# A change to a kernel

A Trainium2 kernel in raw Bass. Each change is traced through the code before it is run; then its result is given, and at the end why.

## The inputs

The reference program's inputs, by name, type and shape:

~~~text
x: float32 [8, 256, 128]
ctx_1024: float32 [8, 64, 128]
L0_attn_W_Q: float32 [16, 64, 128]
L0_attn_W_K: float32 [16, 64, 128]
L0_attn_W_V: float32 [16, 64, 128]
L0_attn_W_O: float32 [16, 128, 64]
L0_xattn_Wq: float32 [128, 128]
L0_xattn_bq: float32 [128]
L0_xattn_Wk: float32 [128, 128]
L0_xattn_bk: float32 [128]
L0_xattn_Wv: float32 [128, 128]
L0_xattn_bv: float32 [128]
L0_xattn_Wo: float32 [128, 128]
L0_xattn_bo: float32 [128]
L0_ffn_router_w: float32 [128, 14]
L0_ffn_rms_w: float32 [14, 128]
L0_ffn_w1: float32 [14, 128, 256]
L0_ffn_w2: float32 [14, 256, 128]
L0_ffn_rms_w_s: float32 [2, 128]
L0_ffn_w1_s: float32 [2, 128, 256]
L0_ffn_w2_s: float32 [2, 256, 128]
L1_attn_W_q: float32 [512, 128]
L1_attn_W_k: float32 [512, 128]
L1_attn_W_v: float32 [128, 128]
L1_attn_W_alpha_w: float32 [512, 128]
L1_attn_W_alpha_b: float32 [512]
L1_attn_W_o: float32 [128, 128]
L1_xattn_Wq: float32 [128, 128]
L1_ffn_router_w: float32 [64, 128]
L1_ffn_e_bias: float32 [64]
L1_ffn_Wg: float32 [64, 128, 64]
L1_ffn_Wu: float32 [64, 128, 64]
L1_ffn_Wd: float32 [64, 64, 128]
L1_ffn_SWg: float32 [128, 128]
L1_ffn_SWu: float32 [128, 128]
L1_ffn_SWd: float32 [128, 128]
~~~

## The kernel

This version passes the check below. Parts that the changes do not touch are left out, as marked.

~~~python
import math
from contextlib import ExitStack
import numpy as np
import concourse.bass as bass
from concourse import mybir
from concourse.alu_op_type import AluOpType as ALU
ACT = mybir.ActivationFunctionType
AX = mybir.AxisListType
F32 = mybir.dt.float32
F32R = mybir.dt.float32r
I32 = mybir.dt.int32
U32 = mybir.dt.uint32
F16 = mybir.dt.float16
ds = bass.ds
B, S, D = 8, 256, 128
N = B * S
T = N // 128
SC = 64
CH = 512
# ... lines 20 to 23 left out
E0, E0R, HID = 16, 14, 256
H1 = 8
E1, I1, K1 = 64, 64, 8
NT = (2 * N + E0R * 127) // 128
# ... lines 28 to 30 left out
ROUND = 12582912.0
LN_EPS, RMS_EPS, EPS = 1e-5, 1.1920929e-07, 1e-8
BIG = 1e30
# ... lines 34 to 41 stand in the diff
        "sh_g": ("u_ready", B * PAIRS),
        "sh_u": ("vo_ready", B * PAIRS // 2),
        "sh_sg": ("u_hi", B * PAIRS),
# ... lines 45 to 49 left out
        "hs_ready": ("s_ready", B * PAIRS + 1),
        "ht_ready": ("fold", 4),
        "xt_done": ("pt_done", B * PAIRS + 3),
        "ht_done": ("masked", 4 * (B * PAIRS + 1)),
# ... lines 54 to 60 stand in the diff
        "xs_out": ("raw_in0", B * SPLITS // 4 * 16),
        "we_in": ("raw_in1", B * SPLITS // 4 * 16),
        "decay_out": ("split_out0", B * SPLITS // 4 * 16),
        "coef_out": ("split_out1", B * SPLITS // 4 * 16),
        "te_done": ("acc_free", B + 2),
        "tok_done": ("halves", 1),
# ... lines 67 to 71 left out
        "shared_added": ("bo_added", 4),
        "ya_in0": ("xg_in0", (NT + 3) // RING * 16),
        "ya_in1": ("xg_in1", (NT + 2) // RING * 16),
# ... lines 75 to 81 stand in the diff
        "f_mask": ("z_out", B * PAIRS // 2 + 3),
        "ys_out1": ("w_vo_in", 32),
# ... lines 84 to 86 left out
    def sem(name):
        name = COUNTS_ON[name][0] if name in COUNTS_ON else name
        if name not in sems:
            sems[name] = ctx.enter_context(nc.semaphore(name))
        return sems[name]
    def on(name, n):
        return COUNTS_ON[name][1] + n
    def sb(name, shape, dt=F32, scope=ctx):
        return scope.enter_context(nc.sbuf_tensor(name, shape, dt))
    with ctx:
        PS = ctx.enter_context(nc.psum_tensor("PS", [128, 8 * CH], F32))
        def bank(n, w=CH, k=1):
            return PS[:, n * CH:n * CH + (k - 1) * CH + w]
        Xp = sb("Xp", [128, (B + 1) * S])
# ... lines 101 to 104 left out
        blockones = sb("blockones", [128, 128])
# ... lines 106 to 119 left out
        neghalf = sb("neghalf", [128, T])
        ctxT = sb("ctxT", [128, B * SC])
        halfones = sb("halfones", [128, 2])
        wx = sb("wx", [128, 4, 128])
        bq = sb("bq", [128, 1])
        brow = sb("brow", [128, 3 * 128])
# ... lines 126 to 133 stand in the diff
        onesr = sb("onesr", [128, 128], F32R)
        wo1 = sb("wo1", [128, 128])
# ... lines 136 to 159 left out
        sa = ExitStack()
        Mh = sb("Mh", [128, H0 * 128], F32R, sa)
        Ml = sb("Ml", [128, H0 * 128], F32R, sa)
        wv = sb("wv", [128, H0 * DH], F32, sa)
        wvh = sb("wvh", [128, H0 * DH], F32R, sa)
        wvl = sb("wvl", [128, H0 * DH], F32R, sa)
        wo = sb("wo", [128, PAIRS, 128], F32, sa)
        xall = sb("xall", [128, (B + 1) * S], F32, sa)
        xh = [sb(f"xh{k}", [128, S], F32R, sa) for k in range(2)]
        xl = [sb(f"xl{k}", [128, S], F32R, sa) for k in range(2)]
        V = sb("V", [128, 2, H0 * DH], F32, sa)
        ZT = sb("ZT", [128, 2, S], F32, sa)
        P = sb("P", [128, 4, 768], F32, sa)
        PT = sb("PT", [128, 2, 2, 384], F32, sa)
        Uh = sb("Uh", [128, CH], F32R, sa)
        Ul = sb("Ul", [128, CH], F32R, sa)
        mn = sb("mn", [128, 2, 4], F32, sa)
        ls = sb("ls", [128, 2, 4], F32, sa)
        rl = sb("rl", [128, 2, 4], F32, sa)
# ... lines 179 to 195 stand in the diff
        RQ = sb("RQ", [128, N], F32, sbs)
        Q = sb("Q", [128, N], F32, sbs)
        SQ = sb("SQ", [128, N], F32, sbs)
        sbs.close()
        sc = ExitStack()
        XS = sb("XS", [128, T, 128], F32, sc)
        XTs = sb("XTs", [128, N], F32, sc)
        Hf = sb("Hf", [128, 4, CH], F32, sc)
        OT = sb("OT", [128, N], F32, sc)
        WS0 = sb("WSh", [128, E0 - E0R, 2 * HID], F32, sc)
        W1E = sb("W1E", [128, E0R * HID], F32, sc)
        W2E = sb("W2E", [128, E0R * HID], F32, sc)
# ... lines 208 to 339 left out
        xrows = nc.dram_tensor("xrows", (N, 128), F32, kind="Internal").ap()
# ... lines 341 to 346 left out
        def scores(par, q):
            r, h = q // 2, q % 2
            c = (2 * par + r) * CH + h * (128 if r == 0 else 256)
# ... lines 350 to 355 stand in the diff
            return brow[:, n * 128:n * 128 + 128].rearrange("p (o d) -> p o d", o=1).to_broadcast([128, w, 128])
        def cols(start, n):
            return slice(start, start + n) if isinstance(start, int) else ds(start, n)
# ... lines 359 to 364 stand in the diff
            return range(4 * c, 4 * c + 4)
        def turn(n, c):
            return NC_ * n + c + (B - NC_ if n > 2 else 0)
        def ln_stats(dve, n, c, src=None):
            for t in tiles(c):
                dve.bn_stats(st[:, t, :], src(t) if src else X[:, t, :]).then_inc(sem("ln_st"), 1)
# ... lines 371 to 383 left out
        def ln_factors(pool, n, c):
            cc, k = slice(2 * c, 2 * c + 2) if n == 2 else slice(4 * c, 4 * c + 4), turn(n, c)
            pool.wait_ge(sem("ln_mv"), k + 1)
            pool.tensor_tensor(rs[:, cc], ms[:, cc], neghalf[:, cc], ALU.pow).then_inc(sem("ln_factor"), 1)
            pool.wait_ge(sem("ln_factor"), 2 * k + 1)
            pool.tensor_tensor(nb[:, cc], nm[:, cc], rs[:, cc], ALU.mult).then_inc(sem("ln_factor"), 1)
        def ln_norm(act, n, c, src=None):
            act.wait_ge(sem("ln_factor"), 2 * turn(n, c) + 2)
            for t in tiles(c):
                act.activation(X[:, t, :], src(t) if src else X[:, t, :], ACT.Identity, scale=rs[:, t:t + 1],
                               bias=nb[:, t:t + 1]).then_inc(sem("ln_x"), 1)
        def ln_transpose(pe, n, c):
            for t in tiles(c):
                pe.wait_ge(sem("ln_x"), T * n + t + 1)
                last = pe.transpose(ln_bank(n, c)[:, t % 4 * 128:t % 4 * 128 + 128], X[:, t, :], ident[:, :])
            last.then_inc(sem("ln_T"), 1)
        def ln_bank(n, c):
            return bank(4 + c if n == 3 and c < 2 else c)
        def ln_hi(act, n, c):
            act.wait_ge(sem("ln_T"), turn(n, c) + 1)
            act.activation(XTh[:, c * CH:c * CH + CH], ln_bank(n, c), ACT.Copy).then_inc(sem("ln_hi"), 1)
        def ln_lo(dve, n, c):
            dve.wait_ge(sem("ln_hi"), turn(n, c) + 1)
            dve.tensor_tensor(XTl[:, c * CH:c * CH + CH], ln_bank(n, c), XTh[:, c * CH:c * CH + CH].bitcast(F32),
                              ALU.subtract).then_inc(sem("ln_lo"), 1)
# ... lines 409 to 430 left out
        def in_turn(first, second, behind):
            for c in range(NC_ + behind):
                if c < NC_:
                    first(c)
                if c >= behind:
                    second(c - behind)
        @block.sync
# ... lines 438 to 450 stand in the diff
                              ("ebias", ebias), ("wsh", wsh)):
                sp.dma_start(dst[tuple([slice(None)] * len(dst.shape))], a[name]).then_inc(sem("l1_in"), 16)
            flat = lambda x, e: x[cols(e, 1), :, :].rearrange("o p n -> p (o n)")
# ... lines 454 to 476 left out
            sp.wait_ge(sem("acc_free"), B + 2)
            for s in range(2):
                sp.wait_ge(sem(f"split_out{s}"), B // 2 * SPLITS // 2 * 16)
            sp.dma_start(WS0[:, :, :], w12f[0:E0 - E0R, :, :].rearrange("e p n -> p e n")).then_inc(sem("we_in"), 16)
# ... lines 481 to 506 left out
            def gates_in(j, s, half):
                for e in range(2):
                    cc = slice(half * 2 * CH, half * 2 * CH + 2 * CH)
                    sp.dma_start(GW[s][64 * e:64 * e + 64, cc],
                                 coef[cols(j * 2 + e, 1), cc].to_broadcast([64, 2 * CH])).then_inc(sem(f"gates_in{s}{half}"), 16)
# ... lines 512 to 542 left out
            for r in range(2):
                sp.wait_ge(sem("last_rows"), on("last_rows", 2 * r + 2))
                tt = slice(T - 4 + 2 * r, T - 2 + 2 * r)
# ... lines 546 to 548 left out
        def _(pool):
            pool.memset(ident[:, :], 0.0).then_inc(sem("zeroed"), 1)
            pool.memset(blockones[:, :], 1.0).then_inc(sem("zeroed"), 1)
# ... lines 552 to 559 stand in the diff
            pool.affine_select(out=cmask[:, 128:256], in_=cmask[:, 128:256], compare_op=ALU.is_ge, fill=BIG,
                               base=0, pattern=[[-1, 128]], channel_multiplier=1).then_inc(sem("consts"), 1)
            pool.affine_select(out=blockones[:, :], in_=blockones[:, :], compare_op=ALU.is_ge, fill=0.0,
                               base=0, pattern=[[-DX, HX], [0, DX]], channel_multiplier=1).then_inc(sem("zeroed"), 1)
            pool.wait_ge(sem("zeroed"), 4)
            pool.affine_select(out=blockones[:, :], in_=blockones[:, :], compare_op=ALU.is_ge, fill=0.0,
                               base=DX - 1, pattern=[[DX, HX], [0, DX]], channel_multiplier=-1).then_inc(sem("consts"), 1)
            pool.memset(xall[:, N:], 0.0).then_inc(sem("consts"), 1)
# ... lines 568 to 577 stand in the diff
                for r, w in ((0, 128), (1, 256)):
                    v = P[:, slot, 256 * r:256 * r + 2 * w].rearrange("p (h c) -> p h c", h=2)
                    f = rl[:, par, 2 * r:2 * r + 2].rearrange("p (h o) -> p h o", o=1).to_broadcast([128, 2, w])
                    last = pool.tensor_tensor(v, v, f, ALU.mult)
                last.then_inc(sem("norm_done"), 1)
            def split(i, m, raw, w):
                pool.wait_ge(sem(f"split_out{m % 2}"), i * SPLITS // 2 * 16 + m // 2 * 16)
                pool.tensor_tensor(WS[m % 2][:, 0:w], raw, ones[:, 0:1].to_broadcast([128, w]), ALU.mult).then_inc(sem("w_rounded"), 1)
            def split_rest(i, m, raw, w):
                pool.wait_ge(sem("w_rounded"), i * SPLITS + m + 1)
                pool.tensor_tensor(WS[m % 2][:, w:2 * w], raw, WS[m % 2][:, 0:w].bitcast(F32), ALU.subtract).then_inc(sem("split_done"), 1)
            def split_step(i, k):
# ... lines 590 to 597 left out
                elif r == 2:
                    pool.wait_ge(sem(f"split_out{m % 2}"), i * SPLITS // 2 * 16 + m // 2 * 16)
                    pool.tensor_tensor(WS[m % 2][:, 0:HID].bitcast(F32), WR[m % 2][:, 0:HID],
                                       rw[:, cols(i * 4 + q, 1)].to_broadcast([128, HID]), ALU.mult).then_inc(sem("w_rounded"), 1)
# ... lines 602 to 605 left out
            with pool.Fori(0, B // 2) as i:
                for k in range(STEPS):
# ... lines 608 to 613 stand in the diff
                pool.wait_ge(sem(f"split_out{s}"), B // 2 * SPLITS // 2 * 16)
            pool.wait_ge(sem("acc_free"), B + 2)
# ... lines 616 to 631 left out
            for c in range(NC_):
                cc = slice(4 * c, 4 * c + 4)
                pool.wait_ge(sem("ln_mv"), turn(1, c) + 1)
                pool.tensor_tensor(rsx[:, cc], msx[:, cc], neghalf[:, cc], ALU.pow).then_inc(sem("rms"), 1)
# ... lines 636 to 643 left out
            pool.tensor_copy(iotaR[:, :, :], iota128[:, :].rearrange("p (r o) -> p r o", o=1).to_broadcast([128, 128, T])).then_inc(sem("route_consts"), 1)
# ... lines 645 to 710 left out
            for s in range(4):
                pool.tensor_copy(fsel[s][:, :, :], sel2[:, s * 2:s * 2 + 2].rearrange("p (e o) -> p e o", o=1)
                                 .to_broadcast([128, 2, 64])).then_inc(sem("f_sel"), 1)
            halves = (slice(0, 8), slice(8, 16))
            for h, tt in enumerate(halves):
                pool.wait_ge(sem("f_step"), F_RECIP * (h + 1))
                pool.tensor_tensor(SF[:, tt, :], SCo[:, tt, :], ebias[:, :].rearrange("p (o e) -> p o e", o=1)
                                   .to_broadcast([128, 8, E1]), ALU.add).then_inc(sem("f_pool"), 1)
            def shared_rest(c):
# ... lines 720 to 722 left out
                pool.tensor_tensor(FHL[:, c % 2, :], FH[:, c % 2, :], FHH[:, c % 2, :].bitcast(F32), ALU.subtract).then_inc(sem("sh_hl"), 1)
# ... lines 724 to 731 left out
            for h, tt in enumerate(halves):
                pool.wait_ge(sem("f_step"), F_GROUPS + h)
                g8 = lambda x: x[:, tt, :].rearrange("p t (g e) -> p (t g) e", e=8)
                pool.tensor_tensor(g8(FM), g8(SF), gm[:, tt, :].rearrange("p t (g o) -> p (t g) o", o=1)
                                   .to_broadcast([128, 64, 8]), ALU.mult).then_inc(sem("f_mask"), 1)
                pool.wait_ge(sem("f_mask"), on("f_mask", h + 1))
                pool.tensor_tensor(FM[:, tt, :], FM[:, tt, :], zero[:, 0:1].rearrange("p (t o) -> p t o", o=1)
                                   .to_broadcast([128, 8, E1]), ALU.add).then_inc(sem("f_pool"), 1)
# ... lines 740 to 745 left out
            for h, tt in enumerate(halves):
                pool.wait_ge(sem("f_hi"), h + 1)
                pool.tensor_tensor(GI1[:, tt, 64:128], FM[:, tt, :], GI1[:, tt, 0:64].bitcast(F32), ALU.subtract).then_inc(sem("gates_split"), 1)
# ... lines 749 to 753 left out
        def _(act):
            def fold_high(n):
# ... lines 756 to 781 stand in the diff
                    c, w = piece(q)
                    act.wait_ge(sem("masked"), g * 4 + q + 1)
                    last = act.activation(P[:, slot, c:c + w], P[:, slot, c:c + w], ACT.Exp, scale=-1.0,
                                          bias=mn[:, par, q:q + 1], accum_out=ls[:, par, q:q + 1])
                last.then_inc(sem("exp_done"), 1)
            with act.Fori(0, B // 2) as i:
                for k in range(STEPS):
                    g = i * STEPS + k
                    act.wait_ge(sem("u_ready"), g + 1)
                    act.activation(Uh[:, :], UB, ACT.Copy).then_inc(sem("u_hi"), 1)
                    exps(g, k)
                    if k % 2:
                        t, half_ = k // 2 % 2, k // 4 % 2
# ... lines 795 to 803 stand in the diff
            for c in range(NC_):
                act.wait_ge(sem("q_pe"), NC_ + c + 1)
                act.activation(RQ[:, c * CH:c * CH + CH], bank(c), ACT.Ln, scale=float(DX)).then_inc(sem("q_act"), 1)
            for c in range(NC_):
                act.wait_ge(sem("q_act"), NC_ + c + 1)
                act.activation(RQ[:, c * CH:c * CH + CH], RQ[:, c * CH:c * CH + CH], ACT.Exp, scale=-0.5).then_inc(sem("q_act"), 1)
            act.wait_ge(sem("ctx_pe"), CTX_PE["ke_ready"])
            act.activation(kTe[:, :], bank(0), ACT.Copy).then_inc(sem("ctx_act"), 1)
            act.wait_ge(sem("ctx_pe"), CTX_PE["ve_ready"])
            act.activation(vE[:, :, :], bank(1, CH, 2)[0:64, :].rearrange("p (b d) -> p b d", b=B), ACT.Copy).then_inc(sem("ctx_act"), 1)
            act.wait_ge(sem("ctx_pe"), CTX_PE["kk_ready"])
            act.activation(KK[:, :], bank(3), ACT.Copy, scale=1.0 / math.sqrt(D)).then_inc(sem("ctx_act"), 1)
            def scaled_rows(c):
                act.wait_ge(sem("rms"), 2 * c + 2)
                for t in tiles(c):
                    act.activation(XS[:, t, :], X[:, t, :], ACT.Identity, scale=rsx[:, t:t + 1], bias=nbx[:, t:t + 1]).then_inc(sem("xs_done"), 1)
            def scaled_T(c):
                act.wait_ge(sem("ln_T"), NC_ + c + 1)
                act.activation(XTs[:, c * CH:c * CH + CH], bank(c), ACT.Copy).then_inc(sem("ln_hi"), 1)
# ... lines 823 to 831 left out
            def shared_sum(c):
                act.wait_ge(sem("down_done"), 4 * c + 4 if c >= 2 else 8)
                act.activation(OT[:, c * CH:c * CH + CH], bank(c), ACT.Copy).then_inc(sem("sums_out"), 1)
            for n in range(8):
# ... lines 836 to 843 left out
                for t in (2 * n, 2 * n + 1):
                    act.activation(X[:, t, :], X[:, t, :], ACT.Identity, scale=rs[:, t:t + 1], bias=nb[:, t:t + 1]).then_inc(sem("ln_x"), 1)
# ... lines 846 to 875 left out
                act.activation(XTh[:, b * S:b * S + S], XT2, ACT.Copy).then_inc(sem("ln_hi"), 1)
# ... lines 877 to 955 left out
                act.activation(XTf[:, c * CH:c * CH + CH], ln_bank(3, c), ACT.Copy).then_inc(sem("ln_hi"), 1)
# ... lines 957 to 970 left out
            for c in range(NC_):
                act.wait_ge(sem("router_T"), c + 1)
                act.activation(FL[:, c * CH:c * CH + CH], bank(4 + c)[0:64, :], ACT.Copy).then_inc(sem("router_out"), 1)
                if c % 2:
                    h = c // 2
                    act.wait_ge(sem("logits_T"), NC_ + h + 1)
                    act.activation(SCo[:, 8 * h:8 * h + 8, :], bank(4 + h).rearrange("p (t e) -> p t e", e=E1), ACT.Exp,
                                   scale=-1.0).then_inc(sem("f_exp"), 1)
# ... lines 979 to 987 left out
            for c in range(NC_):
# ... lines 989 to 997 left out
                act.activation(FHH[:, c % 2, :], FH[:, c % 2, :], ACT.Copy).then_inc(sem("sh_hh"), 1)
            for h in range(2):
                act.wait_ge(sem("f_step"), F_STEPS - 1 + h)
                act.activation(GI1[:, 8 * h:8 * h + 8, 0:64], FM[:, 8 * h:8 * h + 8, :], ACT.Copy).then_inc(sem("f_hi"), 1)
            for c in range(NC_):
                act.wait_ge(sem("gates_T"), c + 1)
                act.activation(SELT1[:, c * CH:c * CH + CH], bank(GATE_BANKS[c]), ACT.Copy).then_inc(sem("gates_out"), 1)
            def coef_out(c):
                act.wait_ge(sem("gates_T"), NC_ + c + 1)
                act.activation(FL[:, c * CH:c * CH + CH], bank(4 + c % 2 * 2)[0:64, :], ACT.Copy).then_inc(sem("coef_T"), 1)
            def round_f(U, k):
                act.wait_ge(sem("fh_done"), U + 1)
                act.activation(FHH[:, (k - 1) % 4, :], FH[:, (k - 1) % 4, :], ACT.Copy).then_inc(sem("fhh_done"), 1)
# ... lines 1011 to 1024 left out
            def final_sum(c):
                act.wait_ge(sem("fdown_done"), E1 * 2 + 7 + c)
                act.activation(OT1[:, c * CH:c * CH + CH], bank(c), ACT.Copy).then_inc(sem("sums_out"), 1)
# ... lines 1028 to 1030 left out
            final_sum(2)
            final_sum(3)
            for c in range(NC_ - 1):
# ... lines 1034 to 1040 stand in the diff
            by_head = lambda n: bank(n).rearrange("p (a d) -> p a d", a=4)
            def fold_rest(n):
                dve.wait_ge(sem("fold_hi"), n + 1)
# ... lines 1044 to 1089 stand in the diff
                dve.memset(scratch[:, 5:6], 0.0)
                for q in range(4):
                    c, w = piece(q)
                    dve.tensor_tensor_reduce(out=P[:, slot, c:c + w], in0=scores(par, q), in1=cmask[:, 256 - w:256],
                                             scale=1.0, scalar=3e38, op0=ALU.add, op1=ALU.min,
# ... lines 1095 to 1105 left out
            def add_out(b, n):
                dve.wait_ge(sem("pv_done"), n)
                x = Xp[:, ds(b * S, S)] if not isinstance(b, int) else Xp[:, b * S:b * S + S]
                dve.tensor_tensor(x, x, OB[:, 0:256], ALU.add).then_inc(sem("acc_free"), 1)
            with dve.Fori(0, B // 2) as i:
                for k in range(STEPS):
                    g = i * STEPS + k
                    mask_and_max(g, k)
                    dve.wait_ge(sem("u_hi"), g + 1)
                    dve.tensor_tensor(Ul[:, :], UB, Uh[:, :].bitcast(F32), ALU.subtract).then_inc(sem("u_lo"), 1)
# ... lines 1116 to 1136 stand in the diff
                if c == 2:
                    copy_z(G // 2 + 3, slice(1, 2))
                dve.wait_ge(sem("acc_free"), 2 * c + 4)
                ln_stats(dve, 0, c)
            add_out(B, G // 2 + 2)
            dve.wait_ge(sem("acc_free"), B + 2)
# ... lines 1143 to 1145 left out
            for c in range(NC_):
                cc = slice(c * CH, c * CH + CH)
# ... lines 1148 to 1163 left out
            dve.tensor_tensor(abr[32:33, :], abias[:, :], abr[0:1, :].bitcast(F32), ALU.subtract).then_inc(sem("l1_split"), 1)
            dve.tensor_tensor(wr1l[:, 0:E1], wr1_in[:, :], wr1h[:, 0:E1].bitcast(F32), ALU.subtract).then_inc(sem("l1_split"), 1)
            dve.tensor_tensor(wdl[:, :], wd_in[:, :], wdh[:, :].bitcast(F32), ALU.subtract).then_inc(sem("l1_split"), 1)
            dve.tensor_scalar(wo1e[:, :], wo1[:, :], EPS / 2, None, ALU.mult)
            dve.tensor_tensor(wshl[:, :], wsh[:, :], wshh[:, :].bitcast(F32), ALU.subtract).then_inc(sem("l1_split"), 1)
# ... lines 1169 to 1173 left out
            for c in range(NC_):
                dve.wait_ge(sem("ln_T"), c + 1)
                dve.tensor_tensor(X[:, 4 * c:4 * c + 4, :], X[:, 4 * c:4 * c + 4, :], bias(2, 4), ALU.add).then_inc(sem("bo_added"), 1)
# ... lines 1177 to 1215 left out
                dve.tensor_scalar(by_tile(chosen[:, :, cc]), RP[:, cc, 0:E0R], 2.9e38, None, ALU.is_ge).then_inc(sem("chosen_done"), 1)
# ... lines 1217 to 1262 left out
            dve.wait_ge(sem("rank_ready"), on("rank_ready", 1))
# ... lines 1264 to 1369 left out
                dve.wait_ge(sem("ln_hi"), turn(2, b) + 1)
# ... lines 1371 to 1624 left out
            def rest_f(U, k):
                dve.wait_ge(sem("fhh_done"), U + 1)
                dve.tensor_tensor(FHL[:, (k - 1) % 4, :], FH[:, (k - 1) % 4, :], FHH[:, (k - 1) % 4, :].bitcast(F32),
                                  ALU.subtract).then_inc(sem("fhl_done"), 1)
# ... lines 1629 to 1656 left out
        def _(pe):
# ... lines 1658 to 1661 left out
            def fold(n):
                pe.wait_ge(sem("w_qk_in"), 32)
                for h in range(4):
                    for m in range(2):
                        rows, p = slice(m * 64, m * 64 + 64), n // 2 * 4 + h
                        last = pe.matmul(fold_bank(n + m)[:, h * 128:h * 128 + 128], w64["q"][rows, p, :], w64["k"][rows, p, :], start=True, stop=True)
                        if h == 3:
                            last.then_inc(sem("fold"), 1)
# ... lines 1670 to 1699 stand in the diff
                    w = slice((2 * p + h) * 128, (2 * p + h) * 128 + 128)
                    last = mm3(UB[:, h * S:h * S + S], (Mh[:, w], Ml[:, w]), (xh[b][:, :], xl[b][:, :]))
                last.then_inc(sem("u_ready"), 1)
            def transposes(g, k):
                slot = (k - 2) % 4
                pe.wait_ge(sem("norm_done"), g + 1)
                pe.wait_ge(sem("pt_done"), g + 1)
                for h in range(2):
                    for j, c in enumerate((h * 128, 256 + h * 256, 384 + h * 256)):
                        last = pe.transpose(bank(4 + h)[:, j * 128:j * 128 + 128], P[:, slot, c:c + 128], ident[:, :])
# ... lines 1710 to 1721 left out
            def heads_out(n, k, turn=None):
                pe.wait_ge(sem("z_out"), n)
                first = (k - 5) % PAIRS
                if first == 0:
                    pe.wait_ge(sem("acc_free"), turn * 2 + k // PAIRS + 2)
                for u in range(2):
                    for r in range(2):
# ... lines 1729 to 1738 stand in the diff
                    b = k // PAIRS
                    if k % PAIRS == 0:
                        pe.wait_ge(sem("xl_done"), i * 2 + b + 1)
                        pe.wait_ge(sem("xh_done"), i * 2 + b + 1)
                    if k % 2 == 0:
# ... lines 1744 to 1749 stand in the diff
                        t, half_ = k // 2 % 2, k // 4 % 2
                        mm3(UB, (xh[b][:, t * 128:t * 128 + 128], xl[b][:, t * 128:t * 128 + 128]),
                            (wvh[:, half_ * CH:half_ * CH + CH], wvl[:, half_ * CH:half_ * CH + CH])).then_inc(sem("vo_ready"), 1)
# ... lines 1753 to 1757 left out
                    mm3(bank(2 * par + 1), (xh[b][:, 128:256], xl[b][:, 128:256]), (Uh[:, :], Ul[:, :]))
                    if par == 0:
                        pe.wait_ge(sem("z_out"), i * (STEPS // 2) + k // 2 + 1)
                    mm3(bank(2 * par, 256), (xh[b][:, 0:128], xl[b][:, 0:128]),
                        (Uh[:, :].rearrange("p (h c) -> p h c", h=2)[:, :, 0:128],
                         Ul[:, :].rearrange("p (h c) -> p h c", h=2)[:, :, 0:128])).then_inc(sem("s_ready"), 1)
            G = B * PAIRS
# ... lines 1765 to 1781 stand in the diff
            pe.wait_ge(sem("l1_in"), 16 * 7)
            pe.wait_ge(sem("q_act"), NC_ + 1)
            pe.matmul(bank(0), wqe[:, 0, :], ctxT[:, :], start=True, stop=True).then_inc(sem("ctx_pe"), 1)
# ... lines 1785 to 1788 left out
            last.then_inc(sem("ctx_pe"), 1)
            for c in range(NC_):
# ... lines 1791 to 1795 left out
                if c == 1:
                    pe.wait_ge(sem("ctx_act"), CTX_ACT["ke_done"])
                    pe.wait_ge(sem("q_act"), NC_ + 4)
                    pe.matmul(bank(3), wqe[:, 1, :], kTe[:, :], start=True, stop=True).then_inc(sem("ctx_pe"), 1)
            pe.wait_ge(sem("ctx_act"), CTX_ACT["kk_done"])
            def gate_logits(c):
                pe.wait_ge(sem("ln_hi"), NC_ + c + 1)
# ... lines 1803 to 1806 left out
            pe.wait_ge(sem("wr_in"), 16)
# ... lines 1808 to 1824 left out
                    pe.wait_ge(sem("chosen_done"), on("chosen_done", n + 1))
# ... lines 1826 to 1841 left out
                pe.wait_ge(sem("chosen_done"), on("chosen_done", NC_))
# ... lines 1843 to 1845 left out
                pe.matmul(TOTAL, ones[:, :], every, start=True, stop=True).then_inc(sem("rank_ready"), 1)
# ... lines 1847 to 2088 left out
                pe.wait_ge(sem("ln_hi"), turn(3, c) + 1)
# ... lines 2090 to 2269 left out
~~~

## The check

Each version is built for the chip and then run in the instruction-level simulator with its race detector on. The run must end, and the outputs must be finite and agree with the reference within bounds. A version can fail by a data race, a semaphore race, a deadlock, NaN or inf, wrong values, a read of memory that it has not written, or a refusal by the build. The simulator fills memory that was never written with NaN and refuses most reads of bytes that still belong to an earlier tile. The race detector takes semaphore waits and drains, with what follows from them, as order. Queue order serves between TensorE's matmuls and transposes, except in the row-tile case below; on another engine it does not order a compute instruction's write after an earlier compute instruction's read, whatever the distance. It also counts as data races, when nothing orders them, two engines on one PSUM bank and 32-partition quadrant, reads included; two matmuls from different row tiles of one tiling mode into one bank and quadrant; and two Pool instructions in which different Q7 cores both read or both write the same 16 partitions, the cores being counted from each operand's start partition. A wait on an engine's compute instruction covers its earlier compute instructions. Most reads of SBUF or PSUM bytes last written under another tensor's name are refused, padding included.

## Change 1, to the kernel above

~~~diff
--- before.py
+++ after.py
@@ -34,8 +34,8 @@
 def decoder_program(nc, a, out):
     CTX_PE = {"ck_ready": 1, "cv_ready": 2, "kn_ready": 3, "gt_ready": 4, "g2_ready": 5, "ke_ready": 6, "ve_ready": 7, "kk_ready": 8}
     CTX_ACT = {"ck_exp": 1, "wq_hi": 2, "g2_done": 10, "ke_done": 11, "ve_done": 12, "kk_done": 13}
-    CTX_DVE = {"ck_biased": 1, "ck_neg": 2, "ck_done": 3, "cv_done": 4, "kn_sum": 5, "gbt_done": 6, "wq_lo": 7, "wr_split": 9}
-    CTX_POOL = {"ck_sq": 1, "kn_done": 2}
+    CTX_DVE = {"ck_biased": 1, "cv_done": 2, "ck_neg": 3, "ck_done": 4, "kn_sum": 5, "gbt_done": 7}
+    CTX_POOL = {"wv_lo": 2, "ck_sq": 3, "wq_lo": 4, "kn_done": 5}
     ctx = ExitStack()
     sems = {}
     COUNTS_ON = {
@@ -54,7 +54,7 @@
         "hs_done": ("vo_done", B * PAIRS // 2 + 1),
         "yt_done": ("xh_done", B + 1),
         "hot_done": ("xl_done", B + 1),
-        "chosen_done": ("fold_lo", 6),
+        "chosen_done": ("fold_lo", 4),
         "route_consts": ("norm_done", B * PAIRS + 2),
         "route_init": ("split_done", B // 2 * SPLITS + 2),
         "yt_ready": ("fold_hi", 6),
@@ -75,7 +75,7 @@
         "ya_in2": ("xg_in2", (NT + 1) // RING * 16),
         "ya_in3": ("xg_in3", NT // RING * 16),
         "diag_done": ("q_done", 4),
-        "rank_ready": ("consts", 8),
+        "rank_ready": ("consts", 6),
         "last_rows": ("lg_exp", 1),
         "ys_out0": ("ctx_in", 64),
         "fgb_ready": ("z_ready", B * PAIRS // 2 + 3),
@@ -126,8 +126,6 @@
         G2 = sb("G2", [128, B, 128])
         wqh = sb("wqh", [128, 128], F32R)
         wql = sb("wql", [128, 128], F32R)
-        wrh = sb("wrh", [128, 128], F32R)
-        wrl = sb("wrl", [128, 128], F32R)
         wr_in = sb("wr_in", [128, E0R])
         abias = sb("abias", [1, CH])
         abr = sb("abr", [128, CH], F32R)
@@ -179,17 +177,15 @@
         rw = sb("rw", [128, E0], F32, sa)
         wraw = ExitStack()
         w64 = {n: sb("w64" + n, [128, PAIRS, 128], F32, wraw) for n in "qk"}
-        cx = ExitStack()
-        ce = sb("ce", [128, 4, 128], F32, cx)
-        ck = sb("ck", [128, 4, 128], F32, cx)
-        cv = sb("cv", [128, 4, 128], F32, cx)
-        csq = sb("csq", [128, 4, 128], F32, cx)
-        GBT = sb("GBT", [128, B, 128], F32, cx)
-        kn = sb("kn", [128, B], F32, cx)
-        cx.close()
         wraw.close()
         WR = [sb(f"WR{k}", [128, 2 * HID], F32, sa) for k in range(2)]
         WS = [sb(f"WS{k}", [128, 4 * HID], F32R, sa) for k in range(2)]
+        ce = sb("ce", [128, 4, 128], F32, sa)
+        ck = sb("ck", [128, 4, 128], F32, sa)
+        cv = sb("cv", [128, 4, 128], F32, sa)
+        csq = sb("csq", [128, 4, 128], F32, sa)
+        GBT = sb("GBT", [128, B, 128], F32, sa)
+        kn = sb("kn", [128, B], F32, sa)
         sa.close()
         sbs = ExitStack()
         EQ = sb("EQ", [128, N], F32, sbs)
@@ -350,6 +346,7 @@
             return PS[:, c:c + (128 if r == 0 else 256)]
         PTP = bank(4, CH, 2).rearrange("p (a c) -> p a c", a=2)[:, :, 0:384]
         UB, OB, ZB = bank(6), bank(7), bank(0)
+        GT_BANKS = (bank(6), bank(1))
         def fold_bank(n):
             return bank(4 + n)
         def bias(n, w):
@@ -359,6 +356,7 @@
         def sum_bank(t):
             return bank(4 + t // 4)[:, t % 4 * 128:t % 4 * 128 + 128]
         GATES_EXP = 7
+        CONTEXT_AT = 1
         RANKS_AT, HOT_AT = 0, {5: (0, 1), 6: (2, 3)}
         STEPS = 2 * PAIRS
         def tiles(c):
@@ -438,13 +436,14 @@
         def _(sp):
             for n in "qk":
                 sp.dma_start(w64[n][:, :, :], a["w64" + n]).then_inc(sem("w_qk_in"), 16)
+            sp.dma_start(xall[:, 0:S], a["xT"][:, 0:S]).then_inc(sem("xT_in"), 16)
             sp.dma_start(ctxT[:, :], a["ctxT"]).then_inc(sem("ctx_in"), 16)
             sp.dma_start(wx[:, :, :], a["wx"]).then_inc(sem("ctx_in"), 16)
             sp.dma_start(brow[:, :], a["brow"]).then_inc(sem("ctx_in"), 16)
             sp.dma_start(bq[:, :], a["bq"]).then_inc(sem("ctx_in"), 16)
-            sp.dma_start(xall[:, 0:N], a["xT"]).then_inc(sem("xT_in"), 16)
             sp.dma_start(wv[:, :], a["wv"]).then_inc(sem("w_vo_in"), 16)
             sp.dma_start(wo[:, :, :], a["wo"]).then_inc(sem("w_vo_in"), 16)
+            sp.dma_start(xall[:, S:N], a["xT"][:, S:]).then_inc(sem("xT_in"), 16)
             sp.dma_start(X, a["x"]).then_inc(sem("x_in"), 16)
             sp.dma_start(wr_in[:, :], a["wr0"]).then_inc(sem("wr_in"), 16)
             for name, dst in (("wd", wd_in), ("abias", abias), ("wo1", wo1), ("wqe", wqe), ("wr1", wr1_in),
@@ -552,8 +551,6 @@
             pool.memset(cmask[:, :], 0.0).then_inc(sem("zeroed"), 1)
             pool.memset(ones[:, :], 1.0).then_inc(sem("consts"), 1)
             pool.memset(neghalf[:, :], -0.5).then_inc(sem("consts"), 1)
-            pool.memset(wrh[:, :].bitcast(F32), 0.0).then_inc(sem("consts"), 1)
-            pool.memset(wrl[:, :].bitcast(F32), 0.0).then_inc(sem("consts"), 1)
             pool.wait_ge(sem("zeroed"), 3)
             pool.affine_select(out=ident[:, :], in_=ident[:, :], compare_op=ALU.not_equal, fill=1.0,
                                base=0, pattern=[[-1, 128]], channel_multiplier=1).then_inc(sem("consts"), 1)
@@ -568,10 +565,14 @@
             pool.memset(P[:, 2, :], 0.0).then_inc(sem("norm_done"), 1)
             pool.memset(PT[:, :, :, :], 0.0).then_inc(sem("pt_done"), 1)
             pool.memset(V[:, :, :], 0.0).then_inc(sem("vo_done"), 1)
+            for n in range(2):
+                cols_n = slice(n * CH, n * CH + CH)
+                pool.wait_ge(sem("fold_hi"), 4 + n + 1)
+                pool.tensor_tensor(wvl[:, cols_n], wv[:, cols_n], wvh[:, cols_n].bitcast(F32), ALU.subtract).then_inc(sem("ctx_pool"), 1)
             pool.wait_ge(sem("ctx_dve"), CTX_DVE["ck_done"])
             pool.tensor_tensor(csq[:, :, :], ck[:, :, :], ck[:, :, :], ALU.mult).then_inc(sem("ctx_pool"), 1)
-            pool.wait_ge(sem("ctx_dve"), CTX_DVE["kn_sum"])
-            pool.tensor_tensor(kn[:, :], kn[:, :], neghalf[:, 0:B], ALU.pow).then_inc(sem("ctx_pool"), 1)
+            pool.wait_ge(sem("ctx_act"), CTX_ACT["wq_hi"])
+            pool.tensor_tensor(wql[:, :], wx[:, 3, :], wqh[:, :].bitcast(F32), ALU.subtract).then_inc(sem("ctx_pool"), 1)
             def divide(g, k):
                 slot, par = (k - 1) % 4, (k - 1) % 2
                 pool.wait_ge(sem("rl_done"), g + 1)
@@ -608,6 +609,8 @@
                     divide(i * STEPS + k, k)
                     split_step(i, k)
             divide(B * PAIRS, 0)
+            pool.wait_ge(sem("ctx_dve"), CTX_DVE["kn_sum"])
+            pool.tensor_tensor(kn[:, :], kn[:, :], neghalf[:, 0:B], ALU.pow).then_inc(sem("ctx_pool"), 1)
             for c in range(NC_):
                 ln_factors(pool, 0, c)
             for s in range(2):
@@ -756,26 +759,28 @@
                 act.wait_ge(sem("fold"), n + 1)
                 act.activation(Mh[:, n * CH:n * CH + CH], fold_bank(n), ACT.Copy, scale=-1.0 / math.sqrt(DH)).then_inc(sem("fold_hi"), 1)
             def value_high(n):
-                act.wait_ge(sem("w_vo_in"), 32)
+                act.wait_ge(sem("w_vo_in"), 16)
                 act.activation(wvh[:, n * CH:n * CH + CH], wv[:, n * CH:n * CH + CH], ACT.Copy).then_inc(sem("fold_hi"), 1)
-            for n in range(4):
+            def split_x(b, slot):
+                act.activation(xh[slot][:, :], xall[:, ds(b * S, S)] if not isinstance(b, int) else xall[:, b * S:b * S + S],
+                               ACT.Copy).then_inc(sem("xh_done"), 1)
+            fold_high(0)
+            act.wait_ge(sem("xT_in"), 16)
+            split_x(0, 0)
+            for n in range(1, 4):
                 fold_high(n)
             act.wait_ge(sem("ctx_dve"), CTX_DVE["ck_biased"])
             act.activation(ce[:, :, :], ck[:, :, :], ACT.Exp).then_inc(sem("ctx_act"), 1)
-            act.activation(wqh[:, :], wx[:, 3, :], ACT.Copy).then_inc(sem("ctx_act"), 1)
-            def split_x(b, slot):
-                act.activation(xh[slot][:, :], xall[:, ds(b * S, S)] if not isinstance(b, int) else xall[:, b * S:b * S + S],
-                               ACT.Copy).then_inc(sem("xh_done"), 1)
-            act.wait_ge(sem("xT_in"), 16)
-            act.wait_ge(sem("consts"), 8)
-            split_x(0, 0)
             for n in range(2):
                 value_high(n)
-            act.wait_ge(sem("ctx_pool"), CTX_POOL["kn_done"])
-            act.wait_ge(sem("ctx_pe"), CTX_PE["g2_ready"])
-            for b in range(B):
-                src = bank(2 + b % 2)[:, b // 2 * 128:b // 2 * 128 + 128]
-                act.activation(G2[:, b, :], src, ACT.Copy, scale=kn[:, b:b + 1]).then_inc(sem("ctx_act"), 1)
+            act.activation(wqh[:, :], wx[:, 3, :], ACT.Copy).then_inc(sem("ctx_act"), 1)
+            act.wait_ge(sem("consts"), 6)
+            def context_out():
+                act.wait_ge(sem("ctx_pool"), CTX_POOL["kn_done"])
+                act.wait_ge(sem("ctx_pe"), CTX_PE["g2_ready"])
+                for b in range(B):
+                    src = bank(2 + b % 2)[:, b // 2 * 128:b // 2 * 128 + 128]
+                    act.activation(G2[:, b, :], src, ACT.Copy, scale=kn[:, b:b + 1]).then_inc(sem("ctx_act"), 1)
             def exps(g, k):
                 par, slot = (k - 1) % 2, (k - 1) % 4
                 for q in range(4):
@@ -795,9 +800,14 @@
                         act.wait_ge(sem("vo_ready"), i * (STEPS // 2) + k // 2 + 1)
                         act.activation(V[:, t, half_ * CH:half_ * CH + CH], UB, ACT.Copy).then_inc(sem("vo_done"), 1)
                     if k in (4, 12):
+                        act.wait_ge(sem("xT_in"), 32)
                         split_x(i * 2 + (1 if k == 4 else 2), 1 if k == 4 else 0)
             exps(B * PAIRS, 0)
-            in_turn(lambda c: ln_norm(act, 0, c), lambda c: ln_hi(act, 0, c), 1)
+            def first_norms(c):
+                ln_norm(act, 0, c)
+                if c == CONTEXT_AT:
+                    context_out()
+            in_turn(first_norms, lambda c: ln_hi(act, 0, c), 1)
             for c in range(NC_):
                 act.wait_ge(sem("q_pe"), c + 1)
                 act.activation(EQ[:, c * CH:c * CH + CH], bank(4 + c), ACT.Exp, bias=bq[:, 0:1]).then_inc(sem("q_act"), 1)
@@ -1034,7 +1044,9 @@
                 ln_norm(act, 5, c, sum_bank)
         @block.vector
         def _(dve):
-            dve.wait_ge(sem("consts"), 7)
+            dve.memset(Xp[:, 0:S], 0.0)
+            dve.memset(bank(2, CH, 2), 0.0).then_inc(sem("s_ready"), 1)
+            dve.wait_ge(sem("consts"), 5)
             dve.memset(sel2[:, 64:72].bitcast(F32), 0.0)
             dve.tensor_tensor(sel2[:, 0:64], ident[:, 0:64], ident[:, 64:128], ALU.add).then_inc(sem("sel2_done"), 1)
             dve.tensor_reduce(halfones[:, :], ident[:, :].rearrange("p (a c) -> p a c", a=2), AX.X, ALU.add).then_inc(sem("halves"), 1)
@@ -1044,46 +1056,33 @@
                 cols = slice(n * CH, n * CH + CH)
                 dve.scalar_tensor_tensor(Ml[:, cols], fold_bank(n), -1.0 / math.sqrt(DH),
                                          Mh[:, cols].bitcast(F32), ALU.mult, ALU.subtract).then_inc(sem("fold_lo"), 1)
-            def value_low(n):
-                cols = slice(n * CH, n * CH + CH)
-                dve.wait_ge(sem("fold_hi"), 4 + n + 1)
-                dve.tensor_tensor(wvl[:, cols], wv[:, cols], wvh[:, cols].bitcast(F32), ALU.subtract).then_inc(sem("fold_lo"), 1)
-            for n in range(4):
+            def split_x(b, slot):
+                dve.tensor_tensor(xl[slot][:, :], xall[:, ds(b * S, S)] if not isinstance(b, int) else xall[:, b * S:b * S + S],
+                                  xh[slot][:, :].bitcast(F32), ALU.subtract).then_inc(sem("xl_done"), 1)
+            fold_rest(0)
+            dve.wait_ge(sem("xh_done"), 1)
+            split_x(0, 0)
+            for n in range(1, 4):
                 fold_rest(n)
             dve.wait_ge(sem("ctx_pe"), CTX_PE["ck_ready"])
             dve.tensor_tensor(ck[:, :, :], by_head(0), bias(0, 4), ALU.add).then_inc(sem("ctx_dve"), 1)
+            dve.wait_ge(sem("ctx_pe"), CTX_PE["cv_ready"])
+            dve.tensor_tensor(cv[:, :, :], by_head(1), bias(1, 4), ALU.add).then_inc(sem("ctx_dve"), 1)
             dve.wait_ge(sem("ctx_act"), CTX_ACT["ck_exp"])
             dve.tensor_scalar(ce[:, :, :], ce[:, :, :], 1.0, -1.0, ALU.min, ALU.add).then_inc(sem("ctx_dve"), 1)
+            dve.wait_ge(sem("fold_lo"), 4)
+            dve.memset(bank(7), 0.0).then_inc(sem("acc_free"), 1)
             dve.wait_ge(sem("ctx_dve"), CTX_DVE["ck_neg"])
             dve.tensor_tensor(ck[:, :, :], ck[:, :, :], ce[:, :, :], ALU.max).then_inc(sem("ctx_dve"), 1)
-            dve.wait_ge(sem("ctx_pe"), CTX_PE["cv_ready"])
-            dve.tensor_tensor(cv[:, :, :], by_head(1), bias(1, 4), ALU.add).then_inc(sem("ctx_dve"), 1)
-            dve.wait_ge(sem("ctx_pe"), CTX_PE["kn_ready"])
-            dve.tensor_scalar(kn[:, :], bank(2, B), float(S), None, ALU.mult).then_inc(sem("ctx_dve"), 1)
-            dve.wait_ge(sem("ctx_pe"), CTX_PE["gt_ready"])
-            dve.tensor_tensor(GBT[:, :, :], bank(0, CH, 2).rearrange("p (b d) -> p b d", b=B),
-                              blockones[:, :].rearrange("p (o d) -> p o d", o=1).to_broadcast([128, B, 128]),
-                              ALU.mult).then_inc(sem("ctx_dve"), 1)
-            def split_x(b, slot):
-                dve.tensor_tensor(xl[slot][:, :], xall[:, ds(b * S, S)] if not isinstance(b, int) else xall[:, b * S:b * S + S],
-                                  xh[slot][:, :].bitcast(F32), ALU.subtract).then_inc(sem("xl_done"), 1)
-            dve.wait_ge(sem("xh_done"), 1)
-            split_x(0, 0)
-            dve.memset(Xp[:, 0:S], 0.0)
-            dve.wait_ge(sem("fold_lo"), 4)
-            dve.memset(bank(7), 0.0).then_inc(sem("acc_free"), 1)
-            for n in range(2):
-                value_low(n)
-            dve.wait_ge(sem("ctx_act"), CTX_ACT["wq_hi"])
-            dve.tensor_tensor(wql[:, :], wx[:, 3, :], wqh[:, :].bitcast(F32), ALU.subtract).then_inc(sem("ctx_dve"), 1)
-            dve.wait_ge(sem("wr_in"), 16)
-            dve.wait_ge(sem("consts"), 7)
-            dve.tensor_copy(wrh[:, 0:E0R], wr_in[:, :]).then_inc(sem("ctx_dve"), 1)
-            dve.wait_ge(sem("ctx_dve"), CTX_DVE["wr_split"] - 1)
-            dve.tensor_tensor(wrl[:, 0:E0R], wr_in[:, :], wrh[:, 0:E0R].bitcast(F32), ALU.subtract).then_inc(sem("ctx_dve"), 1)
-            dve.wait_ge(sem("ctx_act"), CTX_ACT["g2_done"])
-            dve.memset(bank(2, CH, 2), 0.0).then_inc(sem("s_ready"), 1)
-            dve.wait_ge(sem("x_in"), 16)
+            def context_sums():
+                dve.wait_ge(sem("ctx_pe"), CTX_PE["kn_ready"])
+                dve.tensor_scalar(kn[:, :], UB[:, 0:B], float(S), None, ALU.mult).then_inc(sem("ctx_dve"), 1)
+            def context_blocks():
+                dve.wait_ge(sem("ctx_pe"), CTX_PE["gt_ready"])
+                for m in range(2):
+                    dve.tensor_tensor(GBT[:, 4 * m:4 * m + 4, :], GT_BANKS[m].rearrange("p (b d) -> p b d", b=4),
+                                      blockones[:, :].rearrange("p (o d) -> p o d", o=1).to_broadcast([128, 4, 128]),
+                                      ALU.mult).then_inc(sem("ctx_dve"), 1)
             def mask_and_max(g, k):
                 par, slot = (k - 1) % 2, (k - 1) % 4
                 dve.wait_ge(sem("s_ready"), g + 1)
@@ -1116,21 +1115,24 @@
                     if k % 2:
                         copy_pt(g, k)
                         if k in (3, 11):
+                            dve.wait_ge(sem("x_in"), 16)
                             add_out(i * 2 + k // 8, i * (STEPS // 2) + k // 2 + 1)
                         invert(g, k)
                     else:
                         copy_z(i * (STEPS // 2) + k // 2 + 1)
                         invert(g, k)
                         copy_pt(g, k)
-                    if k in (4, 12):
-                        dve.wait_ge(sem("xh_done"), i * 2 + (2 if k == 4 else 3))
-                        split_x(i * 2 + (1 if k == 4 else 2), 1 if k == 4 else 0)
+                    if k in (5, 13):
+                        dve.wait_ge(sem("xh_done"), i * 2 + (2 if k == 5 else 3))
+                        split_x(i * 2 + (1 if k == 5 else 2), 1 if k == 5 else 0)
             G = B * PAIRS
             mask_and_max(G, 0)
             copy_z(G // 2 + 1)
             copy_pt(G, 0)
+            context_sums()
             invert(G, 0)
             copy_z(G // 2 + 2, slice(0, 1))
+            context_blocks()
             for c in range(3):
                 if c == 1:
                     copy_pt(G + 1, 1)
@@ -1670,30 +1672,30 @@
             for n in (0, 2):
                 fold(n)
             pe.wait_ge(sem("ctx_in"), 64)
-            pe.wait_ge(sem("consts"), 7)
             for n in range(2):
                 for p in range(4):
                     dst = bank(n)[:, p * 128:p * 128 + 128]
                     last = pe.matmul(dst, ctxT[:, p * 128:p * 128 + 128], wx[:, n, :], start=True, stop=True)
                 last.then_inc(sem("ctx_pe"), 1)
-            pe.wait_ge(sem("halves"), 1)
-            pe.wait_ge(sem("ctx_pool"), CTX_POOL["ck_sq"])
-            for p in range(4):
-                last = pe.matmul(bank(2)[:, 2 * p:2 * p + 2], csq[:, p, :], halfones[:, :], start=True, stop=True)
-            last.then_inc(sem("ctx_pe"), 1)
-            pe.wait_ge(sem("ctx_dve"), CTX_DVE["ck_done"])
-            pe.wait_ge(sem("ctx_dve"), CTX_DVE["cv_done"])
-            for b in range(B):
-                r = slice(b % 2 * 64, b % 2 * 64 + 64)
-                last = pe.matmul(bank(b % 2)[:, b // 2 * 128:b // 2 * 128 + 128], cv[r, b // 2, :], ck[r, b // 2, :],
-                                 start=True, stop=True)
-            last.then_inc(sem("ctx_pe"), 1)
-            pe.wait_ge(sem("ctx_dve"), CTX_DVE["gbt_done"])
-            pe.wait_ge(sem("ctx_dve"), CTX_DVE["kn_sum"])
-            for b in range(B):
-                last = pe.matmul(bank(2 + b % 2)[:, b // 2 * 128:b // 2 * 128 + 128], GBT[:, b % 2 * 4 + b // 2, :], wx[:, 2, :],
-                                 start=True, stop=True)
-            last.then_inc(sem("ctx_pe"), 1)
+            def context_norms():
+                pe.wait_ge(sem("halves"), 1)
+                pe.wait_ge(sem("ctx_pool"), CTX_POOL["ck_sq"])
+                for p in range(4):
+                    last = pe.matmul(UB[:, 2 * p:2 * p + 2], csq[:, p, :], halfones[:, :], start=True, stop=True)
+                last.then_inc(sem("ctx_pe"), 1)
+            def context_states():
+                pe.wait_ge(sem("ctx_dve"), CTX_DVE["kn_sum"])
+                for b in range(B):
+                    r = slice(b % 2 * 64, b % 2 * 64 + 64)
+                    last = pe.matmul(GT_BANKS[b % 2][:, b // 2 * 128:b // 2 * 128 + 128], cv[r, b // 2, :], ck[r, b // 2, :],
+                                     start=True, stop=True)
+                last.then_inc(sem("ctx_pe"), 1)
+            def context_out():
+                pe.wait_ge(sem("ctx_dve"), CTX_DVE["gbt_done"])
+                for b in range(B):
+                    last = pe.matmul(bank(2 + b % 2)[:, b // 2 * 128:b // 2 * 128 + 128], GBT[:, b % 2 * 4 + b // 2, :], wx[:, 2, :],
+                                     start=True, stop=True)
+                last.then_inc(sem("ctx_pe"), 1)
             def project_u(g, k):
                 b, p = k // PAIRS, k % PAIRS
                 for h in range(2):
@@ -1729,10 +1731,10 @@
                         last = pe.matmul(OB[:, r * 128:r * 128 + 128], ZT[:, u, r * 128:r * 128 + 128], wo[:, first + u, :],
                                          start=first + u + r == 0, stop=first + u == PAIRS - 1, skip_group_check=True)
                 last.then_inc(sem("pv_done"), 1)
-            pe.wait_ge(sem("fold_lo"), 6)
-            pe.wait_ge(sem("consts"), 7)
-            pe.wait_ge(sem("w_vo_in"), 32)
+            pe.wait_ge(sem("fold_lo"), 4)
+            pe.wait_ge(sem("consts"), 5)
             pe.wait_ge(sem("acc_free"), 1)
+            pe.wait_ge(sem("ctx_dve"), CTX_DVE["cv_done"])
             with pe.Fori(0, B // 2) as i:
                 for k in range(STEPS):
                     g = i * STEPS + k
@@ -1744,6 +1746,9 @@
                         pe.wait_ge(sem("vo_done"), i * (STEPS // 2) + k // 2 + 1)
                     project_u(g, k)
                     if k % 2:
+                        if k == 1:
+                            pe.wait_ge(sem("w_vo_in"), 32)
+                            pe.wait_ge(sem("ctx_pool"), CTX_POOL["wv_lo"])
                         heads_out(i * (STEPS // 2) + k // 2 + 1, k, i)
                         transposes(g, k)
                         pe.wait_ge(sem("u_lo"), g + 1)
@@ -1765,17 +1770,24 @@
             pe.wait_ge(sem("vo_done"), G // 2 + 1)
             head_values(G, 0)
             transposes(G, 0)
+            context_norms()
             heads_out(G // 2 + 1, 1)
+            context_states()
             head_values(G + 1, 2, (0,))
             transposes(G + 1, 1)
             head_values(G + 2, 2, (1,))
             heads_out(G // 2 + 3, 3)
+            context_out()
             def project_query(c):
                 cc = slice(c * CH, c * CH + CH)
                 pe.wait_ge(sem("ln_lo"), c + 1)
                 mm3(bank(4 + c), (wqh[:, :], wql[:, :]), (XTh[:, cc], XTl[:, cc])).then_inc(sem("q_pe"), 1)
-            pe.wait_ge(sem("ctx_dve"), CTX_DVE["wq_lo"])
-            in_turn(lambda c: ln_transpose(pe, 0, c), project_query, 2)
+            pe.wait_ge(sem("ctx_pool"), CTX_POOL["wq_lo"])
+            def first_transposes(c):
+                if c == 2:
+                    pe.wait_ge(sem("ctx_act"), CTX_ACT["g2_done"])
+                ln_transpose(pe, 0, c)
+            in_turn(first_transposes, project_query, 2)
             for c in range(NC_):
                 pe.wait_ge(sem("q_sq"), c + 1)
                 pe.matmul(bank(c), blockones[:, :], SQ[:, c * CH:c * CH + CH], start=True, stop=True).then_inc(sem("q_pe"), 1)
~~~

### Trace

1. Hunks in order.
 - Count tables: new CTX_DVE and CTX_POOL; `chosen_done` offset 6→4, `rank_ready` 8→6.
 - wrh, wrl removed.
 - ce, ck, cv, csq, GBT, kn move from an overlay inside wraw to sa, after WS.
 - GT_BANKS = banks 6 and 1; CONTEXT_AT = 1.
 - SP: xT load split in two, both on `xT_in`; the first moves early and the second goes behind wv and wo.
 - Pool: two memsets out; wvl and wql splits in; the kn power moves after the main loop.
 - ACT: first split_x after fold_high(0); value_high waits `w_vo_in` 16 instead of 32; G2 copies move to the first norms; `xT_in` 32 wait in the loop.
 - DVE: bank 2/3 memset first; split_x early; context sums and blocks after the loop; loop split_x at k 5 and 13.
 - PE: context matmuls become three functions after the loop; new waits before the loop, at k == 1 and before transpose 2.

2. Consts count. Two of the increments go with the wrh and wrl memsets, so the total of 8 becomes 6. The waits of 7 that stay become 5, the wait of 8 becomes 6 (the xall tail memset is the last one), and `rank_ready` becomes 6. `fold_lo` loses two value_low increments, so 6 becomes 4 and `chosen_done` follows. These counts agree.

3. CTX_DVE order on the DVE queue: ck bias 1, cv 2, ce 3, ck max 4, kn scale 5, GBT halves 6 and 7. The table gives `cv_done` 2, `ck_neg` 3, `ck_done` 4, `kn_sum` 5, `gbt_done` 7. CTX_POOL: wvl 1 and 2, csq 3, wql 4, kn 5, which matches `wv_lo` 2, `ck_sq` 3, `wq_lo` 4, `kn_done` 5. CTX_ACT: the Exp gives 1, wqh gives 2, and eight G2 copies reach 10. That closes too.

4. Space. PAIRS is 8. w64 takes 2 × 4096 B. The old peak above its base is 8192 + 12288 + 32 B; the new one is WR 4096 + WS 8192 + 12288 + 32 B, about 4 KiB more in sa, less 1 KiB for wrh and wrl. The whole total cannot be formed from the printed lines. The context tensors no longer lie under WS, so their later reads, after the loop, meet their own bytes.

5. Can the moved context work deadlock? PE after the loop: context_norms needs `ck_sq`, which Pool gives before its loop. DVE context_sums waits `kn_ready`, Pool kn waits `kn_sum`, and PE context_states waits `kn_sum`. DVE context_blocks then gives 7, PE context_out gives `g2_ready`, and ACT context_out at c == 1 waits for that and `kn_done`. PE transposes 0 and 1 do not need G2, and transpose 2 waits `g2_done` 10. Pool kn comes before ln_factors, while ACT norm 0 waits for the factors; PE heads_out and context_states do not wait for those. No cycle appears. Before the loop, Pool waits `fold_hi` 5, which needs ACT value_high, which needs `ck_biased` from DVE and `ck_ready` from PE; PE needs only `ctx_in`. No cycle there either.

6. PSUM banks. Banks 2 and 3 are memset by DVE at the start while folds use 4 to 7 and ck and cv use 0 and 1. ck and cv are read out before PE's `cv_done` wait lets the loop write banks 0 and 1. In context_states, odd and even b use different rows, so different row tiles; b % 2 sends them to banks 6 and 1, which keeps the tiles apart. Bank 6 is rewritten only after `kn_sum`, when DVE has read the norms. G2 matmuls go to banks 2 and 3, and ln_transpose reaches bank 2 behind `g2_done`.

7. wvl now comes from Pool. PE heads_out and later projections at k == 1 wait `ctx_pool` 2. wvh is covered, since Pool waited `fold_hi` 5 and 6.

8. Wait on `w_vo_in`. SP issues back to back:
 `sp.dma_start(wv[:, :], a["wv"]).then_inc(sem("w_vo_in"), 16)`
 `sp.dma_start(wo[:, :, :], a["wo"]).then_inc(sem("w_vo_in"), 16)`
 ACT now has `act.wait_ge(sem("w_vo_in"), 16)` and then reads wv. Does 16 mean that wv landed? No wait stands between the two issues, so both are in flight. The DMA page of the Trainium skill says completion is not FIFO per issuing engine, and that with two DMAs in flight on one semaphore the later one's engine increments can fill the earlier one's count. So 16 can be, for example, 10 from wv and 6 from wo, or all from wo. Different increments can meet this wait. Before the change the wait was 32, the sum of both.

9. Does another wait close it? ACT reaches value_high after `xT_in` 16, `fold` 4 and `ck_biased`. `ck_biased` rests on `ctx_in` 64, whose DMAs precede wv. None of these waits on wv alone, nor is wo's issue held until wv is done. It stays open.

10. `xT_in`. The load of `xall[:, 0:S]` and the load of `xall[:, S:N]` both add 16 to it, again without an SP wait between them. Five or more DMAs stand between, but issue order is no completion order. ACT's `act.wait_ge(sem("xT_in"), 16)` before split_x(0, 0) can be met by the second load's increments. The loop's wait of 32 is exact. This is a second instance of the same fault, and it is met earlier on ACT's queue.

11. Contrast in other waits on loads: `w_qk_in` 32 of 32, `ctx_in` 64 of 64, `l1_in` 16·7 of seven loads. Per-slot streams have own names (`split_out0`, `split_out1`). Only the two new 16s are partial counts with a later DMA outstanding.

12. Weighing: counts, banks and wait cycles trace clean, and the space growth is small. The partial waits on `xT_in` and `w_vo_in` hold on every schedule as ambiguous waits, and a stale read of xall or wv would be their consequence. The forecast is that the race detector reports a semaphore race, first at `xT_in` 16 or at `w_vo_in` 16.

Verdict before the run: it fails with a semaphore race (chance of passing: 8 in 100).

### Result

The version failed with a semaphore race.

~~~text
SemaphoreRace: Activation (I-1510) waits for semaphore $101 xT_in >= 16, which can be met by SP (I-54) (incremented it to 16) and also by SP (I-61) (incremented it to 32): on hardware the wait may pass after either.
~~~

## Trying a fix

Step 10 found it: I-54 is the `xall[:, 0:S]` load, I-61 the `xall[:, S:N]` load, both on `xT_in`. Step 8 has the same slip on `w_vo_in`. Each second load must be issued behind the first's full 16; an SP wait does this and leaves every total unchanged.

~~~diff
--- before.py
+++ after.py
@@ -443,5 +443,7 @@
             sp.dma_start(bq[:, :], a["bq"]).then_inc(sem("ctx_in"), 16)
             sp.dma_start(wv[:, :], a["wv"]).then_inc(sem("w_vo_in"), 16)
+            sp.wait_ge(sem("w_vo_in"), 16)
             sp.dma_start(wo[:, :, :], a["wo"]).then_inc(sem("w_vo_in"), 16)
+            sp.wait_ge(sem("xT_in"), 16)
             sp.dma_start(xall[:, S:N], a["xT"][:, S:]).then_inc(sem("xT_in"), 16)
             sp.dma_start(X, a["x"]).then_inc(sem("x_in"), 16)
~~~

Each second increment is now ordered after the 16 that ACT's wait counts, so both waits have one meaning. SP waits only for loads it has already issued, so no cycle arises. Totals stay 32, `ys_out1` keeps its offset, and no semaphore or byte is added. The remaining risk is a fault hidden behind the first: the moved context work against buffers that later loads reuse, where the left-out lines decide. Chance of passing: 76 in 100.

The patched version failed with a data race.

~~~text
RaceCondition: Single-core race (core 0)
WRITE(notfirst) without proper synchronization with prior op READ(GBT) which is PE instruction #1705, but this WRITE is only synchronized with PE instructions through #1704.
Prior Instruction I-5738 :  PE Matmult wait:S[ctx_dve]>=7 out=[dt.float32@PS_set+1024:[[4096, 128], [1, 128]]] in=[dt.float32@wx_set+256:[[512, 128], [1, 128]], dt.float32@GBT_set:[[1024, 128], [1, 128]]] start_tensor_calc=True stop_tensor_calc=True tile_size=(128, 128) tile_position=(0, 0) 
Current Instruction I-914 :  PL Memset out=[dt.float32@notfirst_set:[[224, 128], [1, 224]]] mode=Const constant=1065353216  update:S[split_done]++1
~~~

### A second try, on top of the first

The first fault is gone: no wait on `xT_in` or `w_vo_in` is named. A hidden one shows. Pool's memset of `notfirst`, I-914, writes bytes of `GBT`, which change 1 moved behind `WS` in `sa`; `sa` is closed before later tensors are placed. Pool is ordered through PE #1704. Its wait `acc_free` B + 2 rests on `add_out(B, G // 2 + 2)`, hence on the `pv_done` of `heads_out(G // 2 + 3, 3)`. PE's `context_out()` comes next, and #1705, I-5738, is its first matmul that reads `GBT`. Before the change these reads came ahead of the loop. The memset's line is left out; it is likely just behind that wait. Pool can wait for all eight matmuls. `g2_done` covers them, since ACT waits `g2_ready`, and covers ACT's reads of `kn` too.

~~~diff
--- before.py
+++ after.py
@@ -619,4 +619,5 @@
                 pool.wait_ge(sem(f"split_out{s}"), B // 2 * SPLITS // 2 * 16)
             pool.wait_ge(sem("acc_free"), B + 2)
+            pool.wait_ge(sem("ctx_act"), CTX_ACT["g2_done"])
             pool.iota(iota128[:, :], [[1, 128]], base=0, channel_multiplier=0, allow_small_or_imprecise_dtypes=True).then_inc(sem("route_consts"), 1)
             pool.iota(iotaJ[:, :], [[1, NT]], base=0, channel_multiplier=0, allow_small_or_imprecise_dtypes=True).then_inc(sem("route_consts"), 1)
~~~

The wait orders every later Pool write behind PE's reads of `GBT` and ACT's reads of `kn`. No cycle arises: Pool has already given the power on `kn` and all of `ln_factors(pool, 0, c)`, which is all that ACT's G2 copies need from it. Counts and space stay as they are. The risk left is another engine or a load that reuses these bytes without such a wait, and those placements are partly left out. Chance of passing: 77 in 100.

The patched version passed the check.

The pass shows that the waits clear both reported races; the two SP waits were not run apart, the Pool wait was not run without them, and the patched version was not run on a chip. They cure by real order. SP gives up overlap: `wo` and later loads queue behind `wv`. Pool's later work waits for eight G2 copies, though `g2_ready` orders the reported pair; the need to cover `kn` is unproven. The memset's place behind `acc_free` rests on left-out lines.

## Why change 1 failed

By the DMA page of the Trainium skill, when two DMAs in flight share a semaphore, the later one's early engine completions can fill the earlier one's count. Before the change one DMA loaded `xall[:, 0:N]`, so 16 was its full count, and the wait on `w_vo_in` was for 32, the sum of both loads. By that page a chip would be exposed too: `split_x(0, 0)` could read part of `xall[:, 0:S]` before it lands; how often, with six DMAs between, is not measured. No chip run is shown.

The second fault has another rule: a wait on an engine's compute instruction covers its earlier compute instructions, not its later ones. `GBT` was read ahead of PE's loop before the change, so any wait that rested on a loop matmul covered those reads. Moved behind the last `heads_out`, they are covered only by a wait that rests on them or on something later.

The trace in hindsight. The forecast was right about the first message. Step 10 reached the reported pair, and step 12 allowed it to come first. Step 8's `w_vo_in` fault has the same form; no message reported it.

The trace missed the second fault. Step 4 is false where it says that the context tensors' later reads "meet their own bytes". They no longer lie under `WS`, but tensors placed after `sa.close()` reuse their space, and Pool's write of `notfirst` was not ordered behind PE's reads of `GBT`.

Step 8 is false in "or all from wo": both loads cover 128 partitions, hence 16 engines each, and on one engine wo's increment lands after wv's earlier writes, so wv's increment is already counted. Apart from wv's own 16, only a mixture in which wo gives at most half, such as 10 and 6, makes up 16.

Step 5 is false in "PE needs only `ctx_in`": `fold` first waits `w_qk_in` 32. Both are load counts, so no cycle follows. Its no-cycle finding, with the counts and banks of steps 2, 3 and 6, fits the patched version's pass.

To carry over. When one load is split into two DMAs on the same semaphore, or a wait is lowered to a partial count, check that the second DMA is ordered after the first's full count or after the wait itself, however many other DMAs lie between. Otherwise give each load its own semaphore, or wait for the sum. When reads are moved later, check that every write that reuses their bytes waits for the moved reads, and not only for the work ahead of them.
